# A change to a kernel

A Trainium2 kernel in Tile for eight cores. Each change is traced through the code before it is run; then its result is given, and at the end why.

## The inputs

From the reference program:

~~~python
kernel_name = 'mk_seq_postln_d1_jaxref_r4_4be0c8'
_drawn_inputs = setup_float32
def setup_float32(seed: int=0):
    np.random.seed(seed)
    _w = jnp.asarray
    def _L0_attn_setup():
        import jax, jax.numpy as jnp
        import numpy as np
        D_MODEL = 256
        NHEAD = 16
        WIN = 128
        key = jax.random.key(0)
        k0, k1, k2 = jax.random.split(key, 3)
        B, S = (4, 1024)
        x = jax.random.normal(k0, (B, S, D_MODEL), dtype=jnp.float32)
        Wqkv = jax.random.normal(k1, (D_MODEL, 3 * D_MODEL), dtype=jnp.float32) * 0.02
        bqkv = jnp.zeros((3 * D_MODEL,), dtype=jnp.float32)
        Wout = jax.random.normal(k2, (D_MODEL, D_MODEL), dtype=jnp.float32) * 0.02
        bout = jnp.zeros((D_MODEL,), dtype=jnp.float32)
        return {'x': x, 'Wqkv': Wqkv, 'bqkv': bqkv, 'Wout': Wout, 'bout': bout}
    _L0_attn_in = _L0_attn_setup()
    def _L0_ffn_setup():
        import jax, jax.numpy as jnp
        import numpy as np
        EPS = 1e-05
        def _quantize(W):
            gamma = jnp.mean(jnp.abs(W))
            return jnp.clip(jnp.round(W / (gamma + EPS)), -1.0, 1.0)
        key = jax.random.key(0)
        k_x, k_w1, k_b1, k_w2, k_b2 = jax.random.split(key, 5)
        n_embd = 256
        d_ff = 4 * n_embd
        B, S = (4, 1024)
        bound1 = 1.0 / np.sqrt(n_embd)
        bound2 = 1.0 / np.sqrt(d_ff)
        x = jax.random.normal(k_x, (B, S, n_embd), dtype=jnp.float32)
        W1 = jax.random.uniform(k_w1, (d_ff, n_embd), jnp.float32, -bound1, bound1)
        b1 = jax.random.uniform(k_b1, (d_ff,), jnp.float32, -bound1, bound1)
        W2 = jax.random.uniform(k_w2, (n_embd, d_ff), jnp.float32, -bound2, bound2)
        b2 = jax.random.uniform(k_b2, (n_embd,), jnp.float32, -bound2, bound2)
        return {'x': x, 'W1': W1, 'b1': b1, 'W2': W2, 'b2': b2}
    _L0_ffn_in = _L0_ffn_setup()
    _d = {'L0_attn_x': _L0_attn_in['x'], 'L0_attn_Wqkv': _L0_attn_in['Wqkv'], 'L0_attn_bqkv': _L0_attn_in['bqkv'], 'L0_attn_Wout': _L0_attn_in['Wout'], 'L0_attn_bout': _L0_attn_in['bout'], 'L0_ffn_W1': _L0_ffn_in['W1'], 'L0_ffn_b1': _L0_ffn_in['b1'], 'L0_ffn_W2': _L0_ffn_in['W2'], 'L0_ffn_b2': _L0_ffn_in['b2']}
    _x0 = _d['L0_attn_x']
    _d['L0_attn_x'] = jax.random.normal(jax.random.fold_in(jax.random.key(0), 1), (16, 512, 256), dtype=_x0.dtype)
    del _x0
    return _d
def setup_float32(seed=0):
    import zlib
    import numpy as np
    out = dict(_drawn_inputs(seed))
    spreads = {'L0_attn_bqkv': (0.0, 0.1), 'L0_attn_bout': (0.0, 0.1)}
    factors = {'L0_attn_Wqkv': 8.0, 'L0_ffn_b1': 21.92, 'L0_ffn_b2': 64.0}
    for name, (base, spread) in spreads.items():
        noise = np.random.default_rng([zlib.crc32(name.encode()), seed]).standard_normal(out[name].shape)
        drawn = base * np.exp(spread * noise) if base else spread * noise
        out[name] = jnp.asarray(drawn.astype(out[name].dtype))
    for name, factor in factors.items():
        out[name] = (out[name] * factor).astype(out[name].dtype)
    return out
def setup_inputs():
    return {k: jnp.asarray(v).astype(jnp.bfloat16) for k, v in setup_float32(0).items()}
~~~

## The kernel

This version passes the check below. Lines that stand in the diff are not repeated here, as marked.

~~~python
from contextlib import ExitStack
from concourse import mybir
from concourse.libnrt import (
    PhysicalAddress,
    get_dma_mask_from_physical,
    logical_to_physical_core_id,
)
from concourse.masks import make_identity
ET = mybir.EngineType
ACT = mybir.ActivationFunctionType
OP = mybir.AluOpType
BF = mybir.dt.bfloat16
F32 = mybir.dt.float32
CORES = ("core_a", "core_b", "hbm")
NEG = -1.0e30
SCALE = 1.0 / 16.0
LN_EPS = 1e-5
Q_EPS = 1e-5
def input_shard_spec():
    return {
        "L0_attn_x": (CORES, None, None),
        "L0_ffn_W1": (CORES, None),
        "L0_ffn_W2": (None, CORES),
    }
def row(ap):
    return ap.rearrange("(o n) -> o n", o=1)
class Kernel:
    def __init__(self, tc, ins, outs, es):
        self.tc, self.nc, self.ins, self.out = tc, tc.nc, ins, outs[0]
        self.es = es
        self.const = es.enter_context(tc.sbuf_pool(name="const", bufs=1))
        self.big = es.enter_context(tc.sbuf_pool(name="big", bufs=1))
        self.work = es.enter_context(tc.sbuf_pool(name="work", bufs=2))
        self.psc = es.enter_context(tc.psum_pool(name="psc", bufs=2))
        self.pacc = es.enter_context(tc.psum_pool(name="pacc", bufs=2))
        self.pm = es.enter_context(tc.psum_pool(name="pm", bufs=2))
    def misc(self, shape, dt, name):
        return self.pm.tile(shape, dt, name=name, tag="misc")
    def load(self):
        nc, ins, c, b = self.nc, self.ins, self.const, self.big
        x = ins["L0_attn_x"][:, :, :].rearrange("b (n p) d -> p b n d", p=128)
        self.x = [b.tile([128, 4, 256], BF, name=f"x{i}") for i in range(2)]
        self.wqkv = c.tile([128, 2, 768], BF, name="wqkv")
        nc.sync.dma_start(out=self.x[0][:], in_=x[:, 0])
        nc.scalar.dma_start(
            out=self.wqkv[:],
            in_=ins["L0_attn_Wqkv"][:, :].rearrange("(k p) n -> p k n", p=128),
        )
        self.brow = c.tile([1, 512 + 1024], BF, name="brow")
        nc.sync.dma_start(out=self.brow[:, 0:512], in_=row(ins["L0_attn_bqkv"][0:512]))
        nc.sync.dma_start(out=self.brow[:, 512:1536], in_=row(ins["L0_ffn_b1"][:]))
        self.w1s = c.tile([128, 256], BF, name="w1s")
        self.w2s = c.tile([128, 2, 128], BF, name="w2s")
        nc.scalar.dma_start(out=self.w1s[:], in_=ins["L0_ffn_W1"][:, :])
        nc.scalar.dma_start(
            out=self.w2s[:], in_=ins["L0_ffn_W2"][:, :].rearrange("(o p) f -> p o f", p=128)
        )
        nc.sync.dma_start(out=self.x[1][:], in_=x[:, 1])
        self.bvb = c.tile([128, 256], BF, name="bvb")
        self.boutb = c.tile([128, 256], BF, name="boutb")
        self.b2b = c.tile([128, 256], BF, name="b2b")
        nc.sync.dma_start(
            out=self.bvb[:], in_=row(ins["L0_attn_bqkv"][512:768]).to_broadcast([128, 256])
        )
        nc.sync.dma_start(
            out=self.boutb[:], in_=row(ins["L0_attn_bout"][:]).to_broadcast([128, 256])
        )
        nc.sync.dma_start(out=self.b2b[:], in_=row(ins["L0_ffn_b2"][:]).to_broadcast([128, 256]))
        self.wout = c.tile([128, 2, 256], BF, name="wout")
        nc.scalar.dma_start(
            out=self.wout[:],
            in_=ins["L0_attn_Wout"][:, :].rearrange("(k p) n -> p k n", p=128),
# ... lines 73 to 118 stand in the diff
        for i in range(12):
            nc.tensor.matmul(
                ps[:, i : i + 1], lhsT=self.brow[0:1, 128 * i : 128 * i + 128],
                rhs=self.one[0:1, 0:1], start=True, stop=True,
# ... lines 123 to 129 stand in the diff
            part[:, 0:1], self.w1s[:], axis=mybir.AxisListType.X, op=OP.add,
            apply_absolute_value=True,
        )
        nc.vector.tensor_reduce(
            part[:, 1:2], self.w2s[:].rearrange("p o f -> p (o f)"),
            axis=mybir.AxisListType.X, op=OP.add, apply_absolute_value=True,
        )
# ... lines 137 to 142 stand in the diff
            tot[:], self.allsum[:].rearrange("p r f -> p f r"),
            axis=mybir.AxisListType.X, op=OP.add,
        )
        ps = self.misc([128, 2], F32, "ps_t")
        nc.tensor.matmul(ps[:], lhsT=self.ones_f[:], rhs=tot[:], start=True, stop=True)
        thr = c.tile([128, 2, 2], F32, name="thr")
        n = 1024.0 * 256.0
        nc.vector.tensor_scalar(
            thr[:, 0, :], ps[:], 0.5 / n, 0.5 * Q_EPS, op0=OP.mult, op1=OP.add
        )
        nc.vector.tensor_scalar(
            thr[:, 1, :], ps[:], -0.5 / n, -0.5 * Q_EPS, op0=OP.mult, op1=OP.add
        )
        wq = c.tile([128, 2, 256], BF, name="wq")
        wn = c.tile([128, 2, 256], BF, name="wn")
        for i, w in enumerate((self.w1s[:], self.w2s[:].rearrange("p o f -> p (o f)"))):
            nc.vector.tensor_scalar(wn[:, i, :], w, thr[:, 1, i : i + 1], None, op0=OP.is_lt)
            nc.vector.scalar_tensor_tensor(
                wq[:, i, :], in0=w, scalar=thr[:, 0, i : i + 1], in1=wn[:, i, :],
                op0=OP.is_gt, op1=OP.subtract,
            )
        pt = self.misc([128, 512], BF, "ps_wt")
        for i in range(2):
            for k in range(2):
                o = 256 * i + 128 * k
                nc.tensor.transpose(
                    pt[:, o : o + 128], wq[:, i, 128 * k : 128 * k + 128], self.ident[:]
                )
        wsh = c.tile([128, 512], BF, name="wsh")
        nc.vector.tensor_copy(wsh[:], pt[:])
        cc.remote_dma_broadcast_einops(
# ... lines 174 to 362 stand in the diff
        mv = self.work.tile([128, 2], F32, name="mv")
# ... lines 364 to 383 stand in the diff
            y = w.tile([128, 256], F32, name="y")
            nc.vector.tensor_tensor(y[:], ps[:], xb[:], op=OP.add)
            self.norm(y[:], z[:, i, :])
            pt = self.misc([128, 2, 128], BF, "ps_zt")
            for k in range(2):
                nc.tensor.transpose(pt[:, k, :], z[:, i, 128 * k : 128 * k + 128], self.ident[:])
            nc.vector.tensor_copy(zT[:, :, 128 * i : 128 * i + 128], pt[:])
        hT = w.tile([128, 8, 256], BF, name="hT")
        for f2 in range(4):
            ps = self.misc([128, 2, 256], F32, "ps_h")
            for f1 in range(2):
                f = 2 * f2 + f1
                for k in range(2):
                    nc.tensor.matmul(
                        ps[:, f1, :], lhsT=self.wall[:, f, 128 * k : 128 * k + 128],
                        rhs=zT[:, k, :], start=(k == 0), stop=(k == 1),
                    )
                nc.vector.tensor_scalar(
                    hT[:, f, :], ps[:, f1, :], self.bcol[:, 4 + f : 5 + f], 0.0,
                    op0=OP.add, op1=OP.max,
                )
        o = w.tile([128, 2, 256], BF, name=f"o{b}{u}", bufs=1)
        for i in range(2):
            ps = self.misc([128, 256], F32, "ps_f")
            for f in range(8):
                nc.tensor.matmul(
                    ps[:], lhsT=hT[:, f, 128 * i : 128 * i + 128], rhs=self.wall[:, f, 256:512],
                    start=(f == 0), stop=(f == 7),
                )
            zb = w.tile([128, 256], F32, name="zb")
            nc.gpsimd.tensor_tensor(zb[:], z[:, i, :], self.b2b[:], op=OP.add)
            y = w.tile([128, 256], F32, name="y2")
            nc.vector.tensor_tensor(y[:], ps[:], zb[:], op=OP.add)
            self.norm(y[:], o[:, i, :])
        return o
    def ship(self, cc, ch, o):
        nc, tc = self.nc, self.tc
        sem, land = cc.sems[2 + ch], self.land[ch]
        ov = self.out[:, :, :].rearrange("(r b) (u i p) d -> p r (b u) i d", r=8, u=2, p=128)
        for arm in tc.SwitchCoreId([ET.Pool, ET.SP], n=128):
            rank = arm.logical % 8
            base = arm.logical - rank
            phys = [
                logical_to_physical_core_id(base + r, arm.node_id_4, trn_type="TRN2")
                for r in range(8)
            ]
            if rank == 0:
                if ch == 0:
                    cc.wait_entry_barrier(synchronizes=[t[:] for t in self.land])
                inc = sum(
                    bin(get_dma_mask_from_physical(phys[r], phys[0])).count("1")
                    for r in range(1, 8)
                )
                cc.wait_inc(sem, inc, acquire=[land[:]])
                nc.sync.dma_start(out=ov[:, 0, ch], in_=o[:])
                for r in range(1, 8):
                    nc.sync.dma_start(out=ov[:, r, ch], in_=land[:, r - 1])
            else:
                pa = PhysicalAddress.from_phys(phys[0], node_id=arm.node_id_4)
                cc.remote_dma(
                    land[:, rank - 1], o[:], remote_sem=sem, pid=pa.pnc, routing_id=pa.rid,
                    dma_engine_mask=get_dma_mask_from_physical(phys[rank], phys[0]),
                )
    def run(self):
        tc, nc, b = self.tc, self.nc, self.big
        self.allsum = b.tile([128, 8, 2], F32, name="allsum")
        self.wall = b.tile([128, 8, 512], BF, name="wall")
        self.land = [b.tile([128, 7, 2, 256], BF, name=f"land{i}") for i in range(4)]
# ... lines 452 to 469 stand in the diff
        es.enter_context(tc.nc.allow_low_precision(reason="bf16 operands, fp32 accumulation"))
        Kernel(tc, ins, outs, es).run()
~~~

## The check

Each version is built for the chip and then run in the instruction-level simulator with its race detector on. The run must end, and the outputs must be finite and agree with the reference within bounds. A version can fail by a data race, a semaphore race, a deadlock, NaN or inf, wrong values, a read of memory that it has not written, or a refusal by the build. The simulator fills memory that was never written with NaN and refuses most reads of bytes that still belong to an earlier tile. Tile gives a tile its slot at its first write; tiles of one tag take their slots in the order in which the code first writes them, while other ready work may be reordered; a deadlock over slots is found when the kernel is built.

## Change 1, to the kernel above

~~~diff
--- before.py
+++ after.py
@@ -73,46 +73,67 @@
         )
     def consts(self):
         nc, c = self.nc, self.const
+        I32 = mybir.dt.int32
+        self.one = c.tile([1, 1], BF, name="one")
+        nc.vector.memset(self.one[:], 1.0)
         self.ident = c.tile([128, 128], BF, name="ident")
         make_identity(nc, self.ident[:])
-        self.one = c.tile([1, 1], BF, name="one")
-        nc.vector.memset(self.one[:], 1.0)
+        ci = c.tile([128, 64], I32, name="ci")
+        pi = c.tile([128, 1], I32, name="pi")
+        nc.gpsimd.iota(ci[:], pattern=[[1, 64]], base=0, channel_multiplier=0)
+        nc.gpsimd.iota(pi[:], pattern=[[0, 1]], base=0, channel_multiplier=1)
+        p2 = c.tile([128, 2], I32, name="p2")
+        nc.vector.tensor_scalar(p2[:, 0:1], pi[:], 31, None, op0=OP.bitwise_and)
+        nc.vector.tensor_scalar(p2[:, 1:2], pi[:], 16, None, op0=OP.bitwise_and)
+        cf = c.tile([128, 64], F32, name="cf")
+        nc.vector.tensor_copy(cf[:], ci[:])
+        iu = c.tile([128, 2], F32, name="iu")
+        nc.vector.tensor_copy(iu[:, 0:1], p2[:, 0:1])
+        nc.vector.tensor_scalar(iu[:, 1:2], iu[:, 0:1], 32.0, None, op0=OP.add)
+        self.par = c.tile([128, 2], F32, name="par")
+        nc.vector.tensor_scalar(self.par[:, 1:2], p2[:, 1:2], 1.0 / 16.0, None, op0=OP.mult)
+        nc.vector.tensor_scalar(
+            self.par[:, 0:1], self.par[:, 1:2], -1.0, 1.0, op0=OP.mult, op1=OP.add
+        )
+        self.id32 = c.tile([128, 32], BF, name="id32")
+        nc.vector.tensor_scalar(self.id32[:], cf[:, 0:32], iu[:, 0:1], None, op0=OP.is_equal)
+        self.tri = c.tile([128, 2, 192], BF, name="tri")
+        self.tri4 = c.tile([128, 2, 512], BF, name="tri4")
+        for u in range(2):
+            for o, op in ((0, OP.is_lt), (64, OP.is_gt)):
+                nc.vector.tensor_scalar(
+                    self.tri[:, u, o : o + 64], cf[:], iu[:, u : u + 1], NEG, op0=op, op1=OP.mult
+                )
+        nc.gpsimd.tensor_copy(self.tri[:, :, 128:192], self.tri[:, :, 0:64])
+        for k in range(4):
+            for s in range(2):
+                nc.gpsimd.tensor_copy(
+                    self.tri4[:, :, 256 * s + 64 * k : 256 * s + 64 * k + 64],
+                    self.tri[:, :, 64 * s : 64 * s + 64],
+                )
+        self.onz = c.tile([128, 3, 48], BF, name="onz")
+        nc.vector.memset(self.onz[:], 1.0)
+        nc.vector.memset(self.onz[:, :, 16:32], 0.0)
+        nc.vector.memset(self.onz[64:128, 1, :], 0.0)
+        nc.vector.memset(self.onz[0:64, 2, :], 0.0)
         self.ones_f = c.tile([128, 128], F32, name="ones_f")
-        nc.vector.memset(self.ones_f[:], 1.0)
-        self.id32 = c.tile([128, 32], BF, name="id32")
-        self.tri = c.tile([128, 2, 192], BF, name="tri")
-        nc.gpsimd.memset(self.id32[:], 0.0)
-        nc.gpsimd.memset(self.tri[:], 0.0)
-        for j in range(4):
-            r = slice(32 * j, 32 * j + 32)
-            nc.gpsimd.affine_select(
-                out=self.id32[r, :], in_=self.id32[r, :], compare_op=OP.not_equal,
-                fill=1.0, base=0, pattern=[[-1, 32]], channel_multiplier=1,
-            )
-            for u in range(2):
-                for o, left in ((0, True), (64, False), (128, True)):
-                    sgn = 1 if left else -1
-                    nc.gpsimd.affine_select(
-                        out=self.tri[r, u, o : o + 64], in_=self.tri[r, u, o : o + 64],
-                        compare_op=OP.is_ge, fill=NEG, base=-32 * u * sgn,
-                        pattern=[[sgn, 64]], channel_multiplier=-sgn,
-                    )
-        self.onz = c.tile([128, 3, 64], BF, name="onz")
-        nc.vector.memset(self.onz[:], 0.0)
-        for e in range(2):
-            s = slice(48 * e, 48 * e + 16)
-            nc.vector.memset(self.onz[:, 0, s], 1.0)
-            nc.vector.memset(self.onz[0:64, 1, s], 1.0)
-            nc.vector.memset(self.onz[64:128, 2, s], 1.0)
-        self.par = c.tile([128, 2], F32, name="par")
-        pt = c.tile([128, 2, 16], BF, name="pt")
-        nc.vector.tensor_reduce(
-            self.par[:],
-            self.ident[:].rearrange("p (a e m) -> p e a m", e=2, m=16),
-            axis=mybir.AxisListType.XY, op=OP.add,
-        )
+        nc.gpsimd.memset(self.ones_f[:], 1.0)
         self.epsc = c.tile([128, 1], F32, name="epsc")
         nc.vector.memset(self.epsc[:], LN_EPS)
+        self.mhalf = c.tile([128, 1], F32, name="mhalf")
+        nc.vector.memset(self.mhalf[:], -0.5)
+    def v_tiles(self, b, eng):
+        p = self.big
+        vz = [p.tile([128, 8, 48], BF, name=f"vz{b}{i}") for i in range(4)]
+        vlo = [None] + [p.tile([128, 8, 48], BF, name=f"vl{b}{i}") for i in range(1, 4)]
+        vhi = [p.tile([128, 8, 48], BF, name=f"vh{b}{i}") for i in range(3)]
+        for i in range(4):
+            eng.memset(vz[i][:, :, 16:32], 0.0)
+            if i > 0:
+                eng.memset(vlo[i][64:128, :, :], 0.0)
+            if i < 3:
+                eng.memset(vhi[i][0:64, :, :], 0.0)
+        return dict(b=b, vz=vz, vlo=vlo, vhi=vhi, p=[[None, None], [None, None]], oT=[None, None])
     def bias_cols(self):
         nc = self.nc
         ps = self.misc([128, 12], F32, "ps_b")
@@ -123,7 +144,12 @@
             )
         self.bcol = self.const.tile([128, 12], F32, name="bcol")
         nc.vector.tensor_copy(self.bcol[:], ps[:])
-    def quantize(self, cc):
+        self.bqm = self.const.tile([128, 2, 2], F32, name="bqm")
+        for e in range(2):
+            nc.vector.tensor_scalar(
+                self.bqm[:, e, :], self.bcol[:, 0:2], self.par[:, e : e + 1], None, op0=OP.mult
+            )
+    def quant_sums(self, cc):
         nc, c = self.nc, self.const
         part = c.tile([128, 2], F32, name="part")
         nc.vector.tensor_reduce(
@@ -137,6 +163,8 @@
         cc.remote_dma_broadcast_einops(
             self.allsum[:], part[:], remote_sem=cc.sems[0], repeat="R p f -> S p R f"
         )
+    def quantize(self, cc):
+        nc, c = self.nc, self.const
         cc.wait_inc(cc.sems[0], 16, acquire=[self.allsum[:]])
         tot = c.tile([128, 2], F32, name="tot")
         nc.vector.tensor_reduce(
@@ -174,189 +202,203 @@
             self.wall[:], wsh[:], remote_sem=cc.sems[1], repeat="R p f -> S p R f"
         )
         cc.wait_inc(cc.sems[1], 16, acquire=[self.wall[:]])
-    def project(self, b):
-        nc, p = self.nc, self.big
-        x = self.x[b]
-        xT = p.tile([128, 2, 512], BF, name=f"xT{b}")
+    def transpose_x(self, st):
+        nc, b = self.nc, st["b"]
+        xT = self.big.tile([128, 2, 512], BF, name=f"xT{b}")
         for k in range(2):
             pt = self.misc([128, 512], BF, "ps_xt")
             for i in range(4):
                 nc.tensor.transpose(
-                    pt[:, 128 * i : 128 * i + 128], x[:, i, 128 * k : 128 * k + 128],
+                    pt[:, 128 * i : 128 * i + 128], self.x[b][:, i, 128 * k : 128 * k + 128],
                     self.ident[:],
                 )
-            nc.vector.tensor_copy(xT[:, k, :], pt[:])
-        qT = p.tile([128, 2, 2, 512], BF, name=f"qT{b}")
-        kT = p.tile([128, 2, 512], BF, name=f"kT{b}")
-        for t in range(2):
-            for which in range(2):
-                ps = self.misc([128, 512], F32, "ps_qk")
-                o = 256 * which + 128 * t
-                for k in range(2):
-                    nc.tensor.matmul(
-                        ps[:], lhsT=self.wqkv[:, k, o : o + 128], rhs=xT[:, k, :],
-                        start=(k == 0), stop=(k == 1),
-                    )
-                bc = self.bcol[:, 2 * which + t : 2 * which + t + 1]
-                if which == 0:
-                    for e in range(2):
+            if k == 0:
+                nc.vector.tensor_copy(xT[:, k, :], pt[:])
+            else:
+                nc.scalar.copy(xT[:, k, :], pt[:])
+        st["xT"] = xT
+        st["kT"], st["qT"] = [None, None], [None, None]
+    def project_qk(self, st, t):
+        nc, b, p = self.nc, st["b"], self.big
+        kT = p.tile([128, 512], BF, name=f"kT{b}{t}")
+        qT = p.tile([128, 2, 512], BF, name=f"qT{b}{t}")
+        st["kT"][t], st["qT"][t] = kT, qT
+        for which in (1, 0):
+            ps = self.misc([128, 512], F32, "ps_qk")
+            o = 256 * which + 128 * t
+            for k in range(2):
+                nc.tensor.matmul(
+                    ps[:], lhsT=self.wqkv[:, k, o : o + 128], rhs=st["xT"][:, k, :],
+                    start=(k == 0), stop=(k == 1),
+                )
+            if which == 1:
+                nc.vector.tensor_scalar(kT[:], ps[:], self.bcol[:, 2 + t : 3 + t], None, op0=OP.add)
+            else:
+                for e in range(2):
+                    if e == 0 and b == 0:
+                        nc.scalar.activation(
+                            qT[:, e, :], ps[:], ACT.Identity, scale=self.par[:, e : e + 1],
+                            bias=self.bqm[:, e, t : t + 1],
+                        )
+                    else:
                         nc.vector.tensor_scalar(
-                            qT[:, t, e, :], ps[:], bc, self.par[:, e : e + 1],
-                            op0=OP.add, op1=OP.mult,
+                            qT[:, e, :], ps[:], self.par[:, e : e + 1], self.bqm[:, e, t : t + 1],
+                            op0=OP.mult, op1=OP.add,
                         )
-                else:
-                    nc.vector.tensor_scalar(kT[:, t, :], ps[:], bc, None, op0=OP.add)
-        vt = []
+    def project_v(self, st):
+        nc = self.nc
+        bv = self.bvb[:].rearrange("p (a e d) -> p a e d", e=2, d=16)
         for kb in range(4):
-            v = p.tile([128, 3, 8, 64], BF, name=f"v{b}_{kb}")
-            nc.gpsimd.memset(v[:], 0.0)
             ps = self.misc([128, 256], F32, "ps_v")
             for k in range(2):
                 nc.tensor.matmul(
-                    ps[:], lhsT=xT[:, k, 128 * kb : 128 * kb + 128],
+                    ps[:], lhsT=st["xT"][:, k, 128 * kb : 128 * kb + 128],
                     rhs=self.wqkv[:, k, 512:768], start=(k == 0), stop=(k == 1),
                 )
-            pv = ps[:].rearrange("p (a e d) -> p a e d", e=2, d=16)
-            bv = self.bvb[:].rearrange("p (a e d) -> p a e d", e=2, d=16)
-            for e in range(2):
-                nc.vector.tensor_tensor(
-                    v[:, 0, :, 48 * e : 48 * e + 16], pv[:, :, e, :], bv[:, :, e, :], op=OP.add
-                )
+            v = st["vz"][kb]
+            nc.vector.tensor_tensor(
+                v[:].rearrange("p a (s d) -> p a s d", d=16)[:, :, 0:3:2, :],
+                ps[:].rearrange("p (a e d) -> p a e d", e=2, d=16), bv, op=OP.add,
+            )
             if kb != 0:
-                nc.gpsimd.tensor_copy(v[0:64, 1, :, :], v[0:64, 0, :, :])
+                nc.gpsimd.tensor_copy(st["vlo"][kb][0:64], v[0:64])
             if kb != 3:
-                nc.gpsimd.tensor_copy(v[64:128, 2, :, :], v[64:128, 0, :, :])
-            vt.append(v)
-        return dict(xT=xT, qT=qT, kT=kT, v=vt)
+                nc.gpsimd.tensor_copy(st["vhi"][kb][64:128], v[64:128])
     def mm(self, out, lhsT, rhs, start, pos):
         self.nc.tensor.matmul(
             out, lhsT=lhsT, rhs=rhs, start=start, stop=True, tile_position=pos,
             skip_group_check=True,
         )
-    def qk(self, ps, s, t, j, e, keys, c0, q0, n, first):
-        r = slice(32 * j, 32 * j + 32)
-        for g, k0 in keys:
-            self.mm(
-                ps[32 * g : 32 * g + 32, s, c0 : c0 + n],
-                self.st["kT"][r, t, k0 : k0 + 32], self.st["qT"][r, t, e, q0 : q0 + n],
-                first, (32 * j, 32 * g),
-            )
     def tri_add(self, out, g, j, rhs):
         r = slice(32 * j, 32 * j + 32)
         self.mm(out, self.id32[r, :], rhs, False, (32 * j, 32 * g))
-    def scores(self, b, st):
-        nc = self.nc
-        self.st = st
-        pa = [self.big.tile([128, 16, 512], BF, name=f"pab{b}_{i}") for i in range(2)]
-        pe = self.big.tile([128, 16, 64], BF, name=f"pe{b}")
-        tri = self.tri
-        for pas in (0, 2, 1):
-            if pas < 2:
-                k0 = 128 + 128 * pas
-                kb = 0 if pas == 0 else 384
-                for t in range(2):
-                    for e in range(2):
-                        for jp in range(2):
-                            ps = self.psc.tile([128, 2, 512], F32, name="ps_s", tag="sc")
-                            for s in range(2):
-                                j = 2 * jp + s
-                                r = slice(32 * j, 32 * j + 32)
-                                self.qk(ps, s, t, j, e, [(g, k0 + 32 * g) for g in range(4)],
-                                        64, k0 - 64, 256, True)
-                            for s in range(2):
-                                j = 2 * jp + s
-                                self.qk(ps, s, t, j, e, [(g, k0 + 32 * g) for g in (0, 1)],
-                                        0, k0 - 128, 64, False)
-                                self.qk(ps, s, t, j, e, [(g, k0 + 32 * g) for g in (2, 3)],
-                                        0, k0 + 192, 64, False)
-                            for s in range(2):
-                                j = 2 * jp + s
-                                self.qk(ps, s, t, j, e, [(g, kb + 32 * g) for g in range(4)],
-                                        320, 0 if pas == 0 else 320, 192, False)
-                            for s in range(2):
-                                j = 2 * jp + s
-                                r = slice(32 * j, 32 * j + 32)
-                                for g in range(4):
-                                    rr = slice(32 * g, 32 * g + 32)
-                                    if g < 2:
-                                        o = ps[rr, s, 0:512].rearrange("p (a c) -> p a c", c=256)
-                                        self.tri_add(
-                                            o[:, 0:2, 0:64], g, j,
-                                            tri[r, g % 2, 0:128].rearrange("p (a c) -> p a c", a=2),
-                                        )
-                                    else:
-                                        self.tri_add(ps[rr, s, 0:128], g, j, tri[r, g % 2, 64:192])
-                                    if pas == 0 and g < 2:
-                                        self.tri_add(ps[rr, s, 448:512], g, j, tri[r, g % 2, 64:128])
-                                    if pas == 1 and g >= 2:
-                                        self.tri_add(ps[rr, s, 320:384], g, j, tri[r, g % 2, 0:64])
-                            h0 = 8 * t + 4 * jp + e
-                            nc.scalar.activation(
-                                pa[pas][:, h0 : h0 + 3 : 2, :], ps[:], ACT.Exp, scale=SCALE
+    def scores(self, st, u, t, wide):
+        nc, tri = self.nc, self.tri
+        kT, qT = st["kT"][t], st["qT"][t]
+        if u == 0:
+            segs = [(64, 192, 64, 128, 192), (0, 64, 0, 128, None), (0, 64, 192, None, 64),
+                    (256, 192, 0, 0, 64), (448, 64, 192, 256, 320)]
+            masks = [(0, 0, 384, 2, 0), (1, 0, 0, 1, 64), (1, 448, 0, 1, 0)]
+        else:
+            segs = [(64, 192, 320, 384, 448), (0, 64, 256, 128, 192),
+                    (256, 192, 256, 256, 320), (448, 64, 256, 384, None),
+                    (448, 64, 448, None, 320)]
+            masks = [(0, 0, 0, 1, 64), (0, 384, 0, 1, 64), (1, 64, 384, 2, 0)]
+        P = self.big.tile([128, 8, 512], BF, name=f"p{st['b']}{u}{t}")
+        st["p"][u][t] = P
+        for e in range(2):
+            groups = [range(4)] if wide else [range(0, 2), range(2, 4)]
+            for js in groups:
+                ps = {}
+                for j in js:
+                    if j % 2 == 0:
+                        ps[j] = self.psc.tile([128, 2, 512], F32, name="ps_s", tag="sc")
+                first = set()
+                for (c0, w, q0, klo, khi) in segs:
+                    for j in js:
+                        r = slice(32 * j, 32 * j + 32)
+                        for g in range(4):
+                            k0 = klo if g < 2 else khi
+                            if k0 is None:
+                                continue
+                            k0 += 32 * (g % 2)
+                            self.mm(
+                                ps[j & 2][32 * g : 32 * g + 32, j & 1, c0 : c0 + w],
+                                kT[r, k0 : k0 + 32], qT[r, e, q0 : q0 + w],
+                                (j, g) not in first, (32 * j, 32 * g),
                             )
-            else:
-                for jp in range(2):
-                    ps = self.psc.tile([128, 2, 512], F32, name="ps_s", tag="sc")
-                    for t in range(2):
-                        for e in range(2):
-                            c0 = 128 * t + 64 * e
-                            for s in range(2):
-                                j = 2 * jp + s
-                                self.qk(ps, s, t, j, e, [(g, 384 + 32 * g) for g in (0, 1)],
-                                        c0, 256, 64, t == 0 and e == 0)
-                                self.qk(ps, s, t, j, e, [(g, 32 * g) for g in (2, 3)],
-                                        c0, 192, 64, t == 0 and e == 0)
-                            for s in range(2):
-                                j = 2 * jp + s
-                                r = slice(32 * j, 32 * j + 32)
-                                for g in range(4):
-                                    rr = slice(32 * g, 32 * g + 32)
-                                    m = tri[r, g % 2, 0:64] if g < 2 else tri[r, g % 2, 64:128]
-                                    self.tri_add(ps[rr, s, c0 : c0 + 64], g, j, m)
+                            first.add((j, g))
+                for (half, c0, stride, n, m0) in masks:
+                    for j in js:
+                        r = slice(32 * j, 32 * j + 32)
+                        for gg in range(2):
+                            g = 2 * half + gg
+                            o = ps[j & 2][32 * g : 32 * g + 32, j & 1, :]
+                            if n == 2:
+                                o = o[:, c0 : c0 + 512 - c0].rearrange("p (a c) -> p a c", c=64)
+                                o = o[:, 0 : stride // 64 + 1 : stride // 64, :]
+                                m = tri[r, gg, m0 : m0 + 128].rearrange("p (a c) -> p a c", a=2)
+                            else:
+                                w = 128 if (half, c0) in ((1, 0), (0, 384)) else 64
+                                o = o[:, c0 : c0 + w]
+                                m = tri[r, gg, m0 : m0 + w]
+                            self.tri_add(o, g, j, m)
+                for j in js:
+                    if j % 2 == 0:
+                        h0 = 2 * j + e
+                        nc.scalar.activation(
+                            P[:, h0 : h0 + 3 : 2, :], ps[j][:], ACT.Exp, scale=SCALE
+                        )
+    def edges(self, st):
+        nc, tri = self.nc, self.tri
+        E = self.big.tile([128, 4, 256], BF, name=f"pe{st['b']}")
+        st["edge"] = E
+        for jp in range(2):
+            ps = self.psc.tile([128, 2, 512], F32, name="ps_s", tag="sc")
+            for t in range(2):
+                for e in range(2):
+                    c0 = 128 * t + 64 * e
                     for s in range(2):
                         j = 2 * jp + s
-                        o = pe[:].rearrange("p (t j e) c -> p j t e c", t=2, e=2)
-                        nc.scalar.activation(
-                            o[:, j], ps[:, s, 0:256].rearrange("p (t e c) -> p t e c", t=2, e=2),
-                            ACT.Exp, scale=SCALE,
+                        r = slice(32 * j, 32 * j + 32)
+                        for g in range(4):
+                            k0, q0 = (256 + 32 * g, 128) if g < 2 else (128 + 32 * g, 320)
+                            self.mm(
+                                ps[32 * g : 32 * g + 32, s, c0 : c0 + 64],
+                                st["kT"][t][r, k0 : k0 + 32], st["qT"][t][r, e, q0 : q0 + 64],
+                                c0 == 0, (32 * j, 32 * g),
+                            )
+            for s in range(2):
+                j = 2 * jp + s
+                r = slice(32 * j, 32 * j + 32)
+                for g in range(4):
+                    o = 0 if g < 2 else 256
+                    self.tri_add(
+                        ps[32 * g : 32 * g + 32, s, 0:256], g, j,
+                        self.tri4[r, g % 2, o : o + 256],
+                    )
+            nc.scalar.activation(
+                E[:, 2 * jp : 2 * jp + 2, :], ps[:, :, 0:256], ACT.Exp, scale=SCALE
+            )
+    def attend(self, st, u, t, oT):
+        nc = self.nc
+        P, E = st["p"][u][t], st["edge"]
+        vz, vlo, vhi = st["vz"], st["vlo"], st["vhi"]
+        one = self.onz
+        if u == 0:
+            parts = [(vz[0], 0, 256, 192, 0), (vz[1], 0, 64, 192, 64), (vlo[1], 1, 0, 64, 0),
+                     (vhi[0], 2, 0, 64, 192), (vz[2], 0, 448, 64, 192), (vlo[2], 1, None, 64, 128)]
+        else:
+            parts = [(vz[3], 0, 64, 192, 64), (vz[2], 0, 256, 192, 0), (vlo[3], 1, 448, 64, 0),
+                     (vhi[2], 2, 448, 64, 192), (vz[1], 0, 0, 64, 0), (vhi[1], 2, None, 64, 64)]
+        acc = self.pacc.tile([128, 2, 256], F32, name="acc", tag="acc")
+        first = True
+        for (v, z, c0, w, q0) in parts:
+            for e in (1, 0):
+                cs = slice(0, 16) if e == 0 else slice(16, 48)
+                for so in range(2):
+                    for j in range(4):
+                        lhsT = v[:, 4 * t + j, cs] if so == 0 else one[:, z, cs]
+                        rhs = (
+                            P[:, 2 * j + e, c0 : c0 + w] if c0 is not None
+                            else E[:, j, 128 * t + 64 * e : 128 * t + 64 * e + 64]
                         )
-        st["pa"], st["pe"] = pa, pe
-    def attend(self, b, n, st):
-        nc = self.nc
-        pa, pe, v = st["pa"], st["pe"], st["v"]
-        A, B = pa[0], pa[1]
-        parts = {
-            0: [(A, 320, 0, 128, 0, 0), (A, 0, 0, 64, 1, 1), (A, 64, 64, 64, 1, 0)],
-            1: [(A, 128, 0, 128, 1, 0), (A, 448, 0, 64, 0, 0), (pe, 0, 64, 64, 0, 2),
-                (B, 0, 0, 64, 2, 1), (B, 64, 64, 64, 2, 0)],
-            2: [(B, 128, 0, 128, 2, 0), (A, 256, 0, 64, 1, 0), (A, 0, 64, 64, 1, 2),
-                (pe, 0, 0, 64, 3, 1), (B, 320, 64, 64, 3, 0)],
-            3: [(B, 384, 0, 128, 3, 0), (B, 256, 0, 64, 2, 0), (B, 0, 64, 64, 2, 2)],
-        }[n]
-        acc = self.pacc.tile([128, 4, 128], F32, name="acc", tag="acc")
-        first = True
-        for (P, c0, q0, w, kb, z) in parts:
-            for t in range(2):
-                for e in range(2):
-                    for so in range(2):
-                        for j in range(4):
-                            h = 8 * t + 2 * j + e
-                            lhsT = (
-                                v[kb][:, z, 4 * t + j, 32 * e : 32 * e + 32] if so == 0
-                                else self.onz[:, z, 32 * e : 32 * e + 32]
-                            )
-                            self.mm(
-                                acc[32 * j : 32 * j + 32, 2 * so + t, q0 : q0 + w],
-                                lhsT, P[:, h, c0 : c0 + w], first, (0, 32 * j),
-                            )
-                        first = False
-        lr = self.work.tile([128, 2, 128], F32, name="lr")
-        nc.scalar.activation(lr[:], acc[:, 2:4, :], ACT.Ln)
-        rr = self.work.tile([128, 2, 128], F32, name="rr")
+                        m = 16 + 16 * e
+                        self.mm(
+                            acc[32 * j : 32 * j + m, so, q0 : q0 + w], lhsT, rhs, first,
+                            (0, 32 * j),
+                        )
+                    first = False
+        lr = self.work.tile([128, 256], F32, name="lr")
+        nc.scalar.activation(lr[:], acc[:, 1, :], ACT.Ln)
+        rr = self.work.tile([128, 256], F32, name="rr")
         nc.scalar.activation(rr[:], lr[:], ACT.Exp, scale=-1.0)
-        oT = self.work.tile([128, 2, 128], BF, name="oT")
-        nc.vector.tensor_tensor(oT[:], acc[:, 0:2, :], rr[:], op=OP.mult)
-        return oT
+        nc.vector.tensor_tensor(oT[:, t, :], acc[:, 0, :], rr[:], op=OP.mult)
+    def attention(self, st, u):
+        oT = self.work.tile([128, 2, 256], BF, name="oT")
+        for t in range(2):
+            self.attend(st, u, t, oT)
+        st["oT"][u] = oT
     def norm(self, y, z):
         nc = self.nc
         stt = self.work.tile([128, 6], F32, name="stt")
@@ -364,20 +406,22 @@
         rs = self.work.tile([128, 1], F32, name="rs")
         nc.vector.bn_stats(stt[:], y)
         nc.vector.bn_aggr(mv[:], stt[:])
-        nc.scalar.activation(rs[:], mv[:, 1:2], ACT.Ln, bias=self.epsc[:])
-        nc.scalar.activation(rs[:], rs[:], ACT.Exp, scale=-0.5)
+        nc.gpsimd.scalar_tensor_tensor(
+            rs[:], in0=mv[:, 1:2], scalar=LN_EPS, in1=self.mhalf[:], op0=OP.add, op1=OP.pow
+        )
         nc.vector.tensor_scalar(z, y, mv[:, 0:1], rs[:], op0=OP.subtract, op1=OP.mult)
-    def post(self, b, u, st):
-        nc, w = self.nc, self.work
+    def post(self, st, u):
+        nc, w, b = self.nc, self.work, st["b"]
         z = w.tile([128, 2, 256], BF, name="z")
         zT = w.tile([128, 2, 256], BF, name="zT")
+        oT = st["oT"][u]
         for i in range(2):
             n = 2 * u + i
-            oT = self.attend(b, n, st)
             ps = self.misc([128, 256], F32, "ps_o")
             for k in range(2):
                 nc.tensor.matmul(
-                    ps[:], lhsT=oT[:, k, :], rhs=self.wout[:, k, :], start=(k == 0), stop=(k == 1)
+                    ps[:], lhsT=oT[:, k, 128 * i : 128 * i + 128], rhs=self.wout[:, k, :],
+                    start=(k == 0), stop=(k == 1),
                 )
             xb = w.tile([128, 256], F32, name="xb")
             nc.gpsimd.tensor_tensor(xb[:], self.x[b][:, n, :], self.boutb[:], op=OP.add)
@@ -452,18 +496,38 @@
         nc.scalar.preload_act_table_set("natural_log_exp_and_others")
         self.load()
         self.consts()
+        st = [self.v_tiles(0, nc.vector), self.v_tiles(1, nc.gpsimd)]
         shared = [self.allsum[:], self.wall[:], *[t[:] for t in self.land]]
         with tc.collective(
             replica_groups=[list(range(8))], shared_outs=shared, sems=6
         ) as cc:
+            self.quant_sums(cc)
+            self.transpose_x(st[0])
             self.bias_cols()
-            st0 = self.project(0)
-            self.scores(0, st0)
+            self.project_qk(st[0], 0)
+            self.scores(st[0], 0, 0, False)
+            self.project_qk(st[0], 1)
+            self.edges(st[0])
+            self.project_v(st[0])
+            self.scores(st[0], 0, 1, False)
+            self.transpose_x(st[1])
             self.quantize(cc)
-            st1 = self.project(1)
-            self.scores(1, st1)
+            self.scores(st[0], 1, 0, False)
+            self.project_qk(st[1], 0)
+            self.attention(st[0], 0)
+            self.scores(st[0], 1, 1, False)
+            self.project_qk(st[1], 1)
+            self.project_v(st[1])
             for ch in range(4):
-                o = self.post(ch // 2, ch % 2, (st0, st1)[ch // 2])
+                b, u = ch // 2, ch % 2
+                if ch > 0:
+                    self.attention(st[b], u)
+                if ch < 2:
+                    self.scores(st[1], ch, 0, True)
+                    self.scores(st[1], ch, 1, True)
+                if ch == 0:
+                    self.edges(st[1])
+                o = self.post(st[b], u)
                 self.ship(cc, ch, o)
 def kernel(tc, ins, outs):
     with ExitStack() as es:
~~~

### Trace

1. The diff, in order.
- `consts`: iota tiles `ci`, `pi` (I32) replace `affine_select`. `par`, `id32`, `tri`, `onz` are rebuilt, `onz` as [128,3,48]. `tri4` and `mhalf` are new.
- `v_tiles`: ten [128,8,48] BF tiles per batch replace four [128,3,8,64].
- `bias_cols`: adds `bqm` [128,2,2].
- `quantize` is split; its sums and broadcast on `cc.sems[0]` become `quant_sums`.
- `project` becomes `transpose_x`, `project_qk`, `project_v`, with `kT`, `qT` per `t`.
- `scores` works per (u,t) into `P` [128,8,512]. `edges` fills `E` [128,4,256]. Both use tag "sc".
- `attend` accumulates into `acc` [128,2,256], tag "acc", with M of 16 or 32.
- `norm`: a GpSimd add-then-pow replaces Ln and Exp.
- `post` reads `st["oT"][u]`; `run` is reordered.

2. Constants. `p2[:,0:1]` is p&31 and `p2[:,1:2]` is 0 or 16. `iu` is then p&31 and that plus 32. `par[:,1]` is 16/16 = 1 where bit 4 is set, and `par[:,0]` is its complement. The removed reduction with `e=2, m=16` gave the same parity. `id32` is 1 where c equals p&31, a 32x32 identity per quadrant. `tri` holds NEG where c < r in 0:64, where c > r in 64:128, and the first again in 128:192. All 192 columns are written. `tri4` receives 4 copies of each of two 64-column blocks, 512 columns in all. `onz` has a zero middle third; plane 1 is zero on 64:128 and plane 2 on 0:64. The two pointer scalars used with `qT` are both F32, as the one dtype register requires.

3. Does `scores` cover every column, with the right start flags? For u=0, in 64-wide blocks, the low half (g<2) gets k2 with q1..q3 at 64, k2q0 at 0, k0 with q0..q2 at 256, and k4q3 at 448. The high half gets k3 with q1..q3, k1q3 at 0, k1 with q0..q2, and k5q3. All 512 columns are written in both halves. The only missing pair within two blocks is k4q2. For u=1, low gets k6 with q5..q7, k2q4, k4 with q4..q6, and k6q4 at 448. High gets k7 with q5..q7, k3q4, k5 with q4..q6, and k5q7 at 448. Only k3q5 is missing.
`(j, g) not in first` gives one start per bank and quadrant, because `ps[j & 2][..., j & 1, ...]` gives each j its own bank. The Trainium skill's PSUM page says that the start clears the bits of the whole bank on that quadrant, so later segments overwrite fresh columns and the masks add to them. The row tile 32j is also unique per bank, so two row tiles never meet in one bank.

4. Do the masks fall on the two-block pairs? For u=0, `(0, 0, 384, 2, 0)` views 8 blocks and takes 0:7:6, so columns 0 and 384 get left (k2q0) and right (k0q2). `(1, 0, 0, 1, 64)` has width 128: column 0 gets right (k1q3) and 64 gets left (k3q1). `(1, 448, ...)` gets left (k5q3). For u=1, column 0 low gets right (k2q4). `(0, 384)` at width 128 gives right on k4q6 and left on k6q4. `(1, 64, 384, 2, 0)` slices 64:512, which is 7 blocks, and 0:7:6 lands on 64 and 448: left on k7q5, right on k5q7. Every boundary pair matches the old band of 128.

5. `edges`: g<2 takes keys 256+32g, queries 128, which is k4q2 with the left mask at `tri4` offset 0. For g=2, 128+64 = 192 with queries 320 is k3q5, with the right mask at offset 256. `c0 == 0` starts each bank and quadrant once, before the other three column groups. Both missing pairs are supplied. Calls come after both `project_qk` calls of that batch.

6. `attend`, first trip, u=0: `vz[0]` with columns 256..447 gives q0..q2, k0 and k1. The first matmuls have e=1, `cs` 16:48, so rows 0..15 of each quadrant receive zeros and rows 16..31 the head. Then e=0, M=16, adds onto rows 0..15. Could so=1 clear so=0? `acc` is 2*256*4 = 2048 bytes, one bank; `first = False` stands inside the `so` loop, after the four j. Only so=0 starts, and so=1 overwrites cleared columns. Part two covers 64..255; columns 192..255 are fresh and again e=1 goes first, so no row 0..15 is added to stale data. The last part, `vlo[2]` with `E` at offset 128, is k4q2. For u=1 the last part, `vhi[1]` at offset 64, is k3q5. The middle ones (`vlo[3]` k6q4 at 0, `vhi[2]` k5q7 at 192, `vz[1]` k2,k3 q4) also fit. The output starts at 32j with tile position (0,32j), for M=16 too.

7. Who writes the v bytes? Thirds 0 and 2 come from `project_v` through `0:3:2`, and the middle third from the memset. `vlo` rows 64:128 and `vhi` rows 0:64 are zeroed, and the other halves are copied whole from `v`. The skipped kb=0 and kb=3 match the `None` entries and list lengths. `v`'s output pattern has three free dims, fitting the three-dim tensor-tensor layout.

8. Slots and space. "sc" is two banks times 2, "acc" 1 times 2, "misc" 1 times 2: eight banks. Wide scores hold `ps[0]` and `ps[2]`, exactly two slots, both first written in segment 0 in that order. Each Exp then frees its tile, and it depends on no later tile, so no slot cycle forms. `P` is 8*8192 = 65536 bytes, as `pab` was; V falls from 24576 to 15360. Space does not grow materially.

9. Order in `run`. `attention(st[0],0)` follows both u=0 score calls, `edges` and `project_v`. Chunk 1's attention follows `scores(st[0],1,1)`. Chunk 2's follows chunk 0's st[1] scores and edges, and chunk 3's follows chunk 1's. `oT` has two slots; the third first write, in chunk 2, needs only `post` of chunk 0. `quant_sums` still precedes the wait of 16 on `cc.sems[0]`, and nothing between needs a later peer action.

10. Is `nc.gpsimd.scalar_tensor_tensor(... op0=OP.add, op1=OP.pow)` legal and right? The value is (var+1e-5)^-0.5, equal to the old pair. The Trainium skill does not say whether GpSimd accepts this opcode with pow, so this stays a build risk. `qT` on ScalarE uses Identity, a filler in every table set according to the skill's activation page; scale and bias are [128,1] pointers.

11. Forecast: no fault follows from the printed lines. The riskiest new access is the M=16 accumulation over rows 0..15, closed by `for e in (1, 0)` with the zero third. The remaining doubt is a build refusal, chiefly of the GpSimd pow, then wrong values. The version is expected to pass.

Verdict before the run: it passes the check (chance of passing: 77 in 100).

### Result

The version was refused by the build.

~~~text
ValueError: I-1891: Engine Pool is invalid for TensorScalarPtr instruction. Must be DVE. A scalar_tensor_tensor runs only on the Vector engine (DVE), and the compiler refuses the program. Use nc.vector.scalar_tensor_tensor
~~~

## Trying a fix

Step 10 found this as a build risk. The message's Pool is `nc.gpsimd` in `norm`, and TensorScalarPtr is its `scalar_tensor_tensor`; the engine is refused, and pow is not mentioned. The repair needs DVE. The other printed `scalar_tensor_tensor`, in `quantize`, already runs there.

~~~diff
--- before.py
+++ after.py
@@ -407,5 +407,5 @@
         nc.vector.bn_stats(stt[:], y)
         nc.vector.bn_aggr(mv[:], stt[:])
-        nc.gpsimd.scalar_tensor_tensor(
+        nc.vector.scalar_tensor_tensor(
             rs[:], in0=mv[:, 1:2], scalar=LN_EPS, in1=self.mhalf[:], op0=OP.add, op1=OP.pow
         )
~~~

The instruction moves to the engine that the message demands, with the same operands and value, so `norm` still needs no Ln or Exp. All operands are SBUF columns of F32, and no tile is added. The tiles and their order stay as they were, and Tile orders `bn_aggr`, this instruction and the last `tensor_scalar`. Two risks remain: pow as the second operation may be refused, or a fault elsewhere in the change may have been hidden by the early refusal. Chance of passing: 80 in 100.

The patched version stopped with an error in the simulator.

~~~text
concourse.bass_interp.WorkerFailure: Worker process crashed during simulation: 1 (exit code 1), 2 (exit code 1), 3 (exit code 1), 4 (exit code 1), 5 (exit code 1), 6 (exit code 1), 7 (exit code 1), 8 (exit code 1)
Worker 1 raised NotImplementedError: DVE TensorScalarPtr wait:S[DVE_88]>=67 out=[dt.float32@rs_1888_set:[[1, 128], [1, 1]]] in=[dt.float32@mv_1887_set+1:[[2, 128], [1, 1]], 0.00001, dt.float32@mhalf_188_set:[[1, 128], [1, 1]]] op0=AluOpType.add reverse0=False op1=AluOpType.pow reverse1=False apply_transpose=False is_tensor_scalar_addr=False is_scalar_tensor_tensor=True is_tensor_tensor_scan=False negate_second_output=False  update:S[DVE_88]++1 layer=timed_kernel: pow has no VectorE implementation on trn2 (neuron-cc rejects it); use GpSimd
(The other workers' errors are in this exception's `raised`, and on stderr.)
~~~

### A second try, on top of the first

The first try's cause was half right: Pool was wrong for the fused form, but the move to DVE fell short, because pow has no VectorE implementation on trn2. The new message shows TensorScalarPtr with op0 add, 0.00001 as its scalar, `mv` column 1 as its first tensor and `mhalf` as its second, under op1 pow: it is the patched call in `norm`. The two messages together shut out `scalar_tensor_tensor` with pow on either engine. A repair has to leave pow on GpSimd and split the call. Both operands already exist as [128,1] F32 columns, `epsc` with LN_EPS and `mhalf` with -0.5, so two `nc.gpsimd.tensor_tensor` calls do it, a form that `post` already uses there. Restoring Ln and Exp would undo what the change set out to do in `norm`.

~~~diff
--- before.py
+++ after.py
@@ -407,7 +407,6 @@
         nc.vector.bn_stats(stt[:], y)
         nc.vector.bn_aggr(mv[:], stt[:])
-        nc.vector.scalar_tensor_tensor(
-            rs[:], in0=mv[:, 1:2], scalar=LN_EPS, in1=self.mhalf[:], op0=OP.add, op1=OP.pow
-        )
+        nc.gpsimd.tensor_tensor(rs[:], mv[:, 1:2], self.epsc[:], op=OP.add)
+        nc.gpsimd.tensor_tensor(rs[:], rs[:], self.mhalf[:], op=OP.pow)
         nc.vector.tensor_scalar(z, y, mv[:, 0:1], rs[:], op0=OP.subtract, op1=OP.mult)
     def post(self, st, u):
~~~

The first call leaves var + 1e-5 in `rs`, the second raises it to -0.5. Both work on all 128 partitions from the same start, so each Q7 core reads its own 16 partitions, and Tile orders both accesses to `rs`. No tile or PSUM access is added. The main risk is pow in a two-tensor instruction; the message's hint towards GpSimd speaks for it. The run also stopped inside the simulator, so a later race or wrong value may still show. Chance of passing: 80 in 100.

The patched version passed the check.

The run confirms that the build and the simulator accept add and pow as GpSimd `tensor_tensor` calls, with no race or wrong value; nothing was run on a chip. The patch cures the fault for the check and gives up only the fused form. The first try's "The repair needs DVE" is false: pow has to stay off it. That "A repair has to" split the call is unproven: no run tried a GpSimd `tensor_scalar`. The add alone could also go to `nc.vector`.

## Why change 1 failed

Two rules meet in the rewritten `norm`, and both come from the messages. A scalar_tensor_tensor is refused on Pool, whatever its ALU operations. On trn2, pow has no VectorE implementation, so changing the engine of the fused call exchanges a refusal by the build for an error in the simulator. Before the change, `norm` computed the same value with Ln and Exp activations on ScalarE and used neither the fused opcode nor pow.

On a chip. The build refuses this version, so no program exists and nothing reaches a chip.

The trace in hindsight. Step 10 named the right line and left it as "a build risk". Step 11 then ranked the M=16 accumulation as the riskiest access and forecast a pass. Step 11 tied the doubt chiefly to "the GpSimd pow", but pow is the part that GpSimd accepts in a `tensor_tensor`, as the patched version shows; the opcode around it is what the build refuses there. Opcode and ALU operation both had to be checked against the engine, the operation within its opcode.

The printed code gave a hint but no proof: the earlier kernel's printed scalar_tensor_tensor, in `quantize`, is on `nc.vector`, and its printed `nc.gpsimd` calls are memset, tensor_copy, tensor_tensor and affine_select. Neither rule could be derived from those lines; both needed knowledge of the tools.

The M=16 order of step 6, and the mask and key tables of steps 3 to 5, are unchanged in the patched version. Step 8's total of eight banks is right: four for "sc", two for "acc", two for "misc".

To carry over. When a change moves an elementwise step to another engine, check the exact opcode and each ALU operation within that opcode: scalar_tensor_tensor is refused on Pool and pow has no VectorE implementation on trn2, while a GpSimd tensor_tensor with add or with pow passes.
